# A change to a kernel

A Trainium2 kernel in Tile. Each change is traced through the code before it is run; then its result is given, and at the end why.

## The inputs

From the reference program:

~~~python
kernel_name = 'mk_conv_preact_d2_conv_nchw256_f8a961'
def setup_inputs(seed: int = 0):
    np.random.seed(seed)
    _w = jnp.asarray
    def _rec_inputs():
        import jax
        import jax.numpy as jnp
        _gk = jax.random.key(seed)
        x = -0.0002928 + 1 * jax.random.normal(jax.random.fold_in(_gk, 1), (4, 256, 64, 64), jnp.float32)
        return x
    x = _rec_inputs()
    def _L0_conv_setup():
        import jax, jax.numpy as jnp
        import numpy as np
        from jax import lax
        NUM_HEADS = 8
        HEAD_DIM = 32
        DIM = NUM_HEADS * HEAD_DIM
        SR = 2
        B, H, W = (4, 64, 64)
        key = jax.random.key(seed)
        ks = jax.random.split(key, 6)
        x = jax.random.normal(ks[0], (B, DIM, H, W), dtype=jnp.float32)
        Wq = jax.random.normal(ks[1], (DIM, DIM), dtype=jnp.float32) * (1.0 / np.sqrt(DIM))
        Wk = jax.random.normal(ks[2], (DIM, DIM, SR, SR), dtype=jnp.float32) * (1.0 / np.sqrt(DIM * SR * SR))
        Wv = jax.random.normal(ks[3], (DIM, DIM, SR, SR), dtype=jnp.float32) * (1.0 / np.sqrt(DIM * SR * SR))
        rel_h = jax.random.normal(ks[4], (1, NUM_HEADS, HEAD_DIM, 1, H // SR), dtype=jnp.float32)
        rel_w = jax.random.normal(ks[5], (1, NUM_HEADS, HEAD_DIM, W // SR, 1), dtype=jnp.float32)
        return {'x': x, 'Wq': Wq, 'Wk': Wk, 'Wv': Wv, 'rel_h': rel_h, 'rel_w': rel_w}
    _L0_conv_all = _L0_conv_setup()
    _L0_conv_in = {k: v for k, v in _L0_conv_all.items() if k in ('Wq', 'Wk', 'Wv', 'rel_h', 'rel_w', )}
    del _L0_conv_all
    def _L1_conv_setup():
        import jax, jax.numpy as jnp
        import numpy as np
        from jax import lax
        DIM = 256
        NUM_HEADS = 8
        AREA = 4
        HEAD_DIM = DIM // NUM_HEADS
        def _conv1x1(x, w, b):
            return jnp.einsum('bchw,oc->bohw', x, w) + b[None, :, None, None]
        def _dwconv7(x, w, b):
            y = lax.conv_general_dilated(x, w, window_strides=(1, 1), padding=[(3, 3), (3, 3)], dimension_numbers=('NCHW', 'OIHW', 'NCHW'), feature_group_count=x.shape[1])
            return y + b[None, :, None, None]
        key = jax.random.key(seed)
        ks = jax.random.split(key, 7)
        B, C, H, W = (4, DIM, 64, 64)
        x = jax.random.normal(ks[0], (B, C, H, W), dtype=jnp.float32)
        s = 0.02
        w_qkv = jax.random.normal(ks[1], (3 * C, C), dtype=jnp.float32) * s
        b_qkv = jnp.zeros((3 * C,), dtype=jnp.float32)
        w_pe = jax.random.normal(ks[2], (C, 1, 7, 7), dtype=jnp.float32) * s
        b_pe = jnp.zeros((C,), dtype=jnp.float32)
        w_proj = jax.random.normal(ks[3], (C, C), dtype=jnp.float32) * s
        b_proj = jnp.zeros((C,), dtype=jnp.float32)
        return {'x': x, 'w_qkv': w_qkv, 'b_qkv': b_qkv, 'w_pe': w_pe, 'b_pe': b_pe, 'w_proj': w_proj, 'b_proj': b_proj}
    _L1_conv_all = _L1_conv_setup()
    _L1_conv_in = {k: v for k, v in _L1_conv_all.items() if k in ('w_qkv', 'b_qkv', 'w_pe', 'b_pe', 'w_proj', 'b_proj', )}
    del _L1_conv_all
    return {
        "x": x,
        "L0_conv_Wq": _L0_conv_in["Wq"],
        "L0_conv_Wk": _L0_conv_in["Wk"],
        "L0_conv_Wv": _L0_conv_in["Wv"],
        "L0_conv_rel_h": _L0_conv_in["rel_h"],
        "L0_conv_rel_w": _L0_conv_in["rel_w"],
        "L1_conv_w_qkv": _L1_conv_in["w_qkv"],
        "L1_conv_b_qkv": _L1_conv_in["b_qkv"],
        "L1_conv_w_pe": _L1_conv_in["w_pe"],
        "L1_conv_b_pe": _L1_conv_in["b_pe"],
        "L1_conv_w_proj": _L1_conv_in["w_proj"],
        "L1_conv_b_proj": _L1_conv_in["b_proj"],
    }
~~~

## The kernel

This version passes the check below. Parts that the changes do not touch are left out, as marked.

~~~python
# ... lines 1 to 3 stand in the diff
from concourse import mybir
from concourse.masks import make_identity
from concourse._compat import with_exitstack
FP = mybir.dt.float32
I32 = mybir.dt.int32
AF = mybir.ActivationFunctionType
ALU = mybir.AluOpType
AX = mybir.AxisListType
P = 128
B, C, HH, WW = 4, 256, 64, 64
N = HH * WW
CT = C // P
NH, HD = 8, 32
NAREA = 4
TA = N // NAREA
RA = HH // NAREA
MK = 1024
NKT = MK // P
CH = 512
# ... lines 23 to 28 stand in the diff
EPS = 1e-5
# ... lines 30 to 36 stand in the diff
    ctx: ExitStack,
    tc: tile.TileContext,
    x: bass.AP,
    wq0: bass.AP,
    wk0: bass.AP,
    wv0: bass.AP,
    relh: bass.AP,
    relw: bass.AP,
    wqkv: bass.AP,
    bqkv: bass.AP,
    wpe: bass.AP,
# ... lines 48 to 52 left out
):
    nc = tc.nc
    V, S, G, T = nc.vector, nc.scalar, nc.gpsimd, nc.tensor
    const = ctx.enter_context(tc.tile_pool(name="const", bufs=1))
    pool = ctx.enter_context(tc.tile_pool(name="work", bufs=1))
    psum = ctx.enter_context(tc.tile_pool(name="psum", bufs=1, space=bass.MemoryType.PSUM))
    dram = ctx.enter_context(tc.tile_pool(name="dram", bufs=1, space=bass.MemoryType.DRAM))
    xv = x.rearrange("b (t p) n -> b p t n", p=P)
    ov = out.rearrange("b (t p) n -> b p t n", p=P)
    xmid = [[dram.tile([P, CT, CH], FP, name=f"xmid_{b}_{c}") for c in range(NCH)] for b in range(B)]
    vals = [[dram.tile([P, CT, CH], FP, name=f"vals_{b}_{c}") for c in range(NCH)] for b in range(B)]
    conv = [[dram.tile([P, CT, CH], FP, name=f"conv_{b}_{c}") for c in range(NCH)] for b in range(B)]
    def chunk_tile(name):
        return pool.tile([P, CT, CH], FP, tag="chunk", name=name, bufs=6)
    def load_chunk(b, c, name):
        xc = chunk_tile(f"{name}_{b}_{c}")
        nc.sync.dma_start(xc, xv[b][:, :, c * CH : (c + 1) * CH])
        return xc
    first = [load_chunk(0, c, "xs") for c in range(4)]
    wq0_sb = const.tile([P, CT, C], FP, name="wq0_sb")
    wk0_sb = const.tile([P, CT, 4, C], FP, name="wk0_sb")
    wv0_sb = const.tile([P, CT, 4, C], FP, name="wv0_sb")
    wqkv_sb = const.tile([P, CT, 3, C], FP, name="wqkv_sb")
    wp_sb = const.tile([P, CT, C], FP, name="wp_sb")
    S.dma_start(wk0_sb, wk0.rearrange("(t p) k o -> p t k o", p=P))
    S.dma_start(wv0_sb, wv0.rearrange("(t p) k o -> p t k o", p=P))
    S.dma_start(wq0_sb, wq0.rearrange("(t p) o -> p t o", p=P))
    relh_sb = const.tile([P, CT, 32], FP, name="relh_sb")
    relw_sb = const.tile([P, CT, 32], FP, name="relw_sb")
    S.dma_start(relh_sb, relh.rearrange("(t p) j -> p t j", p=P))
    S.dma_start(relw_sb, relw.rearrange("(t p) j -> p t j", p=P))
    G.dma_start(wqkv_sb, wqkv.rearrange("(t p) k o -> p t k o", p=P))
    G.dma_start(wp_sb, wproj.rearrange("(t p) o -> p t o", p=P))
    wpe_sb = const.tile([P, CT, NTAP], FP, name="wpe_sb")
    G.dma_start(wpe_sb, wpe.rearrange("(t p) k -> p t k", p=P))
    bqkv_sb = const.tile([P, 3, CT], FP, name="bqkv_sb")
    G.dma_start(bqkv_sb, bqkv.rearrange("k (t p) -> p k t", p=P))
    bpe_sb = const.tile([P, CT], FP, name="bpe_sb")
    G.dma_start(bpe_sb, bpe.rearrange("(t p) -> p t", p=P))
    bproj_sb = const.tile([P, CT], FP, name="bproj_sb")
    G.dma_start(bproj_sb, bproj.rearrange("(t p) -> p t", p=P))
    bpv_sb = const.tile([P, CT], FP, name="bpv_sb")
    V.tensor_add(bpv_sb, bpe_sb, bqkv_sb[:, 2, :])
    gmat = const.tile([P, P // 8, 8], FP, name="gmat")
    G.memset(gmat, 0.125)
    G.affine_select(
        out=gmat, in_=gmat, compare_op=ALU.is_ge, fill=0.0, base=0,
        pattern=[[-8, P // 8], [0, 8]], channel_multiplier=1,
    )
    G.affine_select(
        out=gmat, in_=gmat, compare_op=ALU.is_ge, fill=0.0, base=7,
        pattern=[[8, P // 8], [0, 8]], channel_multiplier=-1,
    )
# ... lines 106 to 112 stand in the diff
    sums = const.tile([P, 2, len(BLOCKS) * UNITS], FP, name="sums")
    def ps_pair(name):
        return psum.tile([P, 2, CH], FP, tag="s", name=name, bufs=3)
    plan = {}
# ... lines 117 to 126 stand in the diff
        made = {}
        def aggregate():
# ... lines 129 to 135 stand in the diff
        def means():
            mv, mean, dev = made["mv"], made["gmean"], made["dev"]
            ps = ps_pair(f"gm_{name}")[:, 0, :CT]
            T.matmul(ps, lhsT=gmat, rhs=mv[:, :, 0], start=True, stop=True)
            S.copy(mean, ps)
            V.tensor_sub(dev, mv[:, :, 0], mean)
            V.tensor_mul(dev, dev, dev)
            V.tensor_add(dev, dev, mv[:, :, 1])
        def variances():
            ps = ps_pair(f"gv_{name}")[:, 0, :CT]
            T.matmul(ps, lhsT=gmat, rhs=made["dev"], start=True, stop=True)
            S.activation(made["gvar"], ps, AF.Identity, bias=eps)
# ... lines 148 to 166 stand in the diff
        pairs = [ps_pair("s"), ps_pair("s")]
# ... lines 168 to 174 stand in the diff
            S.activation(p[i], pairs[i], AF.Exp, scale=SCALE)
        return p
    def weighted(unit, j, p, av):
        v = unit[3]()
        for h in range(4):
            T.matmul(
# ... lines 181 to 222 stand in the diff
        areas = {}
        seen = {}
        def look(c):
            seen[c] = first[c] if b == 0 and c < len(first) else load_chunk(b, c, "xs")
        def add_stats(c):
            for t in range(CT):
                V.bn_stats(out=stats_of(key)[:, t, c, :], in_=seen[c][:, t, :])
        taps = {}
        def load(a):
            areas[a] = [load_chunk(b, 2 * a + half, "xa") for half in range(2)]
        def make_taps(a):
            h = pool.tile([P, CT, TA], FP, tag="h", name=f"taps_{b}_{a}", bufs=3)
            taps[a] = h.rearrange("p t (u w n) -> p t u w n", u=2, w=2)
            for half, part in enumerate(areas.pop(a)):
                pixels = part.rearrange("p t (i u j w) -> p t u w i j", u=2, w=2, j=32)
                for t in range(CT):
                    for i in range(2):
                        normalize(
                            key,
# ... lines 242 to 273 stand in the diff
        plan_norm(key, prep + 4, 1)
        for a in range(NAREA):
# ... lines 276 to 287 stand in the diff
        def norm_chunk(c):
            for t in range(CT):
# ... lines 290 to 296 stand in the diff
                    T.matmul(
# ... lines 298 to 304 stand in the diff
            V.tensor_add(xcs[c], xcs[c], atts["A", b, c])
        def store_chunk(c):
            xc = xcs.pop(c)
            for t in range(CT):
                V.bn_stats(out=stats_of(("B", b))[:, t, c, :], in_=xc[:, t, :])
            nc.sync.dma_start(xmid[b][c], xc)
        for c in range(NCH):
            g = u + 2 * c
            at(g - 2, 4, lambda c=c: fetch(c))
            at(g - 1, 1, lambda c=c: norm_chunk(c))
            at(g - 1, 4, lambda c=c: make_q(c))
            at(g + 2, 4, lambda c=c: load_residual(c))
            at(g + 3, 4, lambda c=c: add_residual(c))
            at(g + 3, 5, lambda c=c: store_chunk(c))
# ... lines 319 to 327 stand in the diff
        ]
    def plan_b(b, u):
        key = ("B", b)
        hs = {}
        def load(a):
            hs[a] = pool.tile([P, CT, TA], FP, tag="h", name=f"h1_{b}_{a}", bufs=3)
            for half in range(2):
                nc.sync.dma_start(hs[a][:, :, half * CH : (half + 1) * CH], xmid[b][2 * a + half])
# ... lines 336 to 357 stand in the diff
                    T.matmul(
# ... lines 359 to 367 stand in the diff
                    T.matmul(
                        ps[:, qd, :], lhsT=wqkv_sb[:, t, 0, qd * P : (qd + 1) * P],
# ... lines 370 to 379 stand in the diff
            at(g - 5, 2, lambda a=a: norm(a))
            for qd in range(2):
                at(g - 4, 1 + 4 * qd, lambda a=a, qd=qd: make_k(a, qd))
            for half in range(2):
                at(g - 2 - half, 1, lambda a=a, half=half: make_v(a, 1 - half))
        for c in range(NCH):
            at(u + 2 * c - 1, 4, lambda c=c: make_q(c))
        rest = {}
        def load_rest(c):
            cv = chunk_tile(f"cv_{b}_{c}")
            xm = chunk_tile(f"xm_{b}_{c}")
            nc.sync.dma_start(cv, conv[b][c])
            nc.sync.dma_start(xm, xmid[b][c])
            rest[c] = cv, xm
        def add_conv(c):
            V.tensor_add(rest[c][0], rest[c][0], atts["B", b, c])
        def project(c):
            cv, xm = rest[c]
            ps = ps_pair(f"ops_{b}_{c}")
            for to in range(CT):
                for t in range(CT):
                    T.matmul(
# ... lines 402 to 409 stand in the diff
            nc.sync.dma_start(ov[b][:, :, c * CH : (c + 1) * CH], xm)
        for c in range(NCH):
# ... lines 412 to 425 stand in the diff
        ]
    def plan_values(b, c, start):
        made = {}
        def load():
            made["h"] = chunk_tile(f"hv_{b}_{c}")
            nc.sync.dma_start(made["h"], xmid[b][c])
        def norm():
            for t in range(CT):
                normalize(("B", b), made["h"][:, t, :], made["h"][:, t, :], t)
        def values():
            h = made.pop("h")
            ps = ps_pair(f"vals_ps_{b}_{c}")
            for t in range(CT):
                for tt in range(CT):
                    T.matmul(
# ... lines 441 to 446 stand in the diff
        when = int(start * NKT)
# ... lines 448 to 458 stand in the diff
                    made["v"][:, lo - top : hi - top, :],
# ... lines 460 to 482 stand in the diff
        taps = [(0, 0)] + [
# ... lines 484 to 491 stand in the diff
        u = i * UNITS
        if layer == "A":
            units += plan_a(b, u, u - UNITS)
            ends[b] = u + UNITS
# ... lines 496 to 553 stand in the diff
    ps = ps_pair("count")[0:1, 0, 0:1]
    T.matmul(ps, lhsT=least, rhs=ones[:, 0:1], start=True, stop=True)
    V.tensor_scalar(bad, ps, -1.0, float(P), ALU.mult, ALU.add)
class PairUnit:
    def __init__(self, group, qd, s):
        self.group, self.qd, self.s = group, qd, s
@with_exitstack
def general_path(
    ctx: ExitStack,
    tc: tile.TileContext,
# ... lines 564 to 576 left out
):
    nc = tc.nc
    V, S, G, T = nc.vector, nc.scalar, nc.gpsimd, nc.tensor
    const = ctx.enter_context(tc.tile_pool(name="gconst", bufs=1))
    pool = ctx.enter_context(tc.tile_pool(name="gwork", bufs=1))
    psum = ctx.enter_context(tc.tile_pool(name="gpsum", bufs=1, space=bass.MemoryType.PSUM))
    xv = x.rearrange("b (t p) n -> b p t n", p=P)
    ov = out.rearrange("b (t p) n -> b p t n", p=P)
    def load_x(b):
        tiles = []
        for a in range(NAREA):
            xt = pool.tile([P, CT, TA], FP, tag="x", name=f"x_{a}", bufs=5)
            nc.sync.dma_start(xt, xv[bass.ds(b, 1)].rearrange("o p t n -> p (o t) n")[:, :, a * TA : (a + 1) * TA])
            tiles.append(xt)
        return tiles
    wq0_sb = const.tile([P, CT, C], FP, name="wq0_sb")
    wk0_sb = const.tile([P, CT, 4, C], FP, name="wk0_sb")
    wv0_sb = const.tile([P, CT, 4, C], FP, name="wv0_sb")
    wqkv_sb = const.tile([P, CT, 3, C], FP, name="wqkv_sb")
    wp_sb = const.tile([P, CT, C], FP, name="wp_sb")
    S.dma_start(wk0_sb, wk0.rearrange("(t p) k o -> p t k o", p=P))
    S.dma_start(wv0_sb, wv0.rearrange("(t p) k o -> p t k o", p=P))
    S.dma_start(wq0_sb, wq0.rearrange("(t p) o -> p t o", p=P))
    relh_sb = const.tile([P, CT, 32], FP, name="relh_sb")
    relw_sb = const.tile([P, CT, 32], FP, name="relw_sb")
    S.dma_start(relh_sb, relh.rearrange("(t p) j -> p t j", p=P))
    S.dma_start(relw_sb, relw.rearrange("(t p) j -> p t j", p=P))
    G.dma_start(wqkv_sb, wqkv.rearrange("(t p) k o -> p t k o", p=P))
    G.dma_start(wp_sb, wproj.rearrange("(t p) o -> p t o", p=P))
    wpe_sb = const.tile([P, CT, 49], FP, name="wpe_sb")
    G.dma_start(wpe_sb, wpe.rearrange("(t p) k -> p t k", p=P))
    bqkv_sb = const.tile([P, 3, CT], FP, name="bqkv_sb")
    G.dma_start(bqkv_sb, bqkv.rearrange("k (t p) -> p k t", p=P))
    bpe_sb = const.tile([P, CT], FP, name="bpe_sb")
    G.dma_start(bpe_sb, bpe.rearrange("(t p) -> p t", p=P))
    bproj_sb = const.tile([P, CT], FP, name="bproj_sb")
    G.dma_start(bproj_sb, bproj.rearrange("(t p) -> p t", p=P))
    bv_row = const.tile([1, C], FP, name="bv_row")
    G.dma_start(bv_row, bqkv[2:3, :])
    ident = const.tile([P, P], FP, name="ident")
    make_identity(nc, ident)
    gmat = const.tile([P, P // 8, 8], FP, name="gmat")
    G.memset(gmat, 0.125)
    G.affine_select(
# ... lines 621 to 623 left out
    G.affine_select(
# ... lines 625 to 628 left out
    neghalf = const.tile([P, CT], FP, name="neghalf")
    G.memset(neghalf, -0.5)
    ones_row = const.tile([1, P], FP, name="ones_row")
    G.memset(ones_row, 1.0)
# ... lines 633 to 638 left out
    bv_bc = const.tile([P, C], FP, name="bv_bc")
    bv_ps = ps_small("bv_ps")
    T.matmul(bv_ps[:, :C], lhsT=ones_row, rhs=bv_row, start=True, stop=True)
    V.tensor_copy(bv_bc, bv_ps[:, :C])
    def stats_tile(name):
        return pool.tile([P, CT, 2 * NAREA, 6], FP, tag="st", name=name, bufs=2)
    def add_stats(st, xt, a, half):
        for t in range(CT):
            V.bn_stats(out=st[:, t, 2 * a + half, :], in_=xt[:, t, half * CH : (half + 1) * CH])
    def group_stats(st, name):
        mv = pool.tile([P, CT, 2], FP, tag="mv", name=f"mv_{name}", bufs=2)
        for t in range(CT):
            V.bn_aggr(out=mv[:, t, :], in_=st[:, t].rearrange("p c s -> p (c s)"))
        mean_ps = ps_small(f"gm_{name}")
        T.matmul(mean_ps[:, :CT], lhsT=gmat, rhs=mv[:, :, 0], start=True, stop=True)
        mean = pool.tile([P, CT], FP, tag="gmean", name=f"gmean_{name}", bufs=2)
        V.tensor_copy(mean, mean_ps[:, :CT])
        dev = pool.tile([P, CT], FP, tag="dev", name=f"dev_{name}", bufs=2)
# ... lines 657 to 661 left out
        var = pool.tile([P, CT], FP, tag="gvar", name=f"gvar_{name}", bufs=2)
        V.tensor_scalar_add(var, var_ps[:, :CT], EPS)
        rstd = pool.tile([P, CT], FP, tag="rstd", name=f"rstd_{name}", bufs=2)
# ... lines 665 to 682 left out
        tiles = pair_tiles("k", MK, 6, name)
# ... lines 684 to 687 left out
    def v_tile(name):
        v = pool.tile([P, NKT, NH // 2, 3, HD], FP, tag="v", name=name, bufs=2)
        for kt in range(NKT):
            G.memset(v[:, kt, :, 1, :], 1.0)
        return v
    def by_head_pairs(ap):
        return ap.rearrange("p (g e d) -> p g e d", e=2, d=HD)
    def spread_heads(tiles, cols, ps, bias):
        for i in range(4):
            dst = tiles[i % 2][64 * (i // 2) : 64 * (i // 2) + 32, cols]
            rows = slice(32 * i, 32 * i + 32)
# ... lines 699 to 704 left out
    def project_heads(tiles, cols, w, h, hcols, bias, name, wide=False):
        ps = ps_any(name, wide)
# ... lines 707 to 710 left out
        qt, half = n // 2, n % 2
# ... lines 712 to 724 left out
        V.tensor_reduce(u.nm, u.mx, AX.X, ALU.max, negate=True)
    def max_rows(u):
        ps = ps_small("nm_rows")
# ... lines 728 to 735 left out
    def probs(u, kt):
        s = ps_wide("s_exp")
        for i in range(2):
            rows = slice(64 * i, 64 * i + 33)
# ... lines 740 to 744 left out
        S.activation(p, s, AF.Exp, scale=SCALE)
# ... lines 746 to 752 left out
    def divide(u, av):
        rc = pool.tile([P, CH], FP, tag="rc", name="rc", bufs=2)
        for i in range(2):
            o = slice(64 * i + 32 * u.s, 64 * i + 32 * u.s + 32)
            d = slice(64 * i + 32 - 32 * u.s, 64 * i + 64 - 32 * u.s)
            V.reciprocal(rc[o, :], av[d, :])
            row = 32 * (u.s + 2 * i)
            V.tensor_mul(u.att[row : row + 32, u.qd, :], av[o, :], rc[o, :])
    def attend(groups, side):
        units = [PairUnit(g, g % 2, s) for g in range(len(groups)) for s in range(2)]
# ... lines 763 to 770 left out
        for ui, u in enumerate(units):
            nx = units[ui + 1] if ui + 1 < len(units) else None
            u.v, u.att = u.v_of(), u.att_of()
            av = psum.tile([P, CH], FP, tag="av", name="av", bufs=1)
            todo = side.get(ui, [])
            done = 0
            before = None
            for j in range(NKT):
# ... lines 779 to 790 left out
                before = p
# ... lines 792 to 798 left out
        return pool.tile([P, CT, CH], FP, tag="att", name=name, bufs=3)
    def layer0(b, xs):
        st = stats_tile(f"st0")
# ... lines 802 to 804 left out
        mean, rstd = group_stats(st, f"0")
        ks = [k_tiles(f"k0_{qd}") for qd in range(2)]
        v = v_tile(f"v0")
        for a in range(NAREA):
            h = pool.tile([P, CT, RP * WW], FP, tag="h", name=f"h_0kv_{a}", bufs=2)
            taps = h[:, :, :TA].rearrange("p t (u w n) -> p t u w n", u=2, w=2)
# ... lines 811 to 817 left out
            for qd in range(2):
# ... lines 819 to 828 left out
                for i in range(4):
                    rows = slice(32 * i, 32 * i + 32)
# ... lines 831 to 845 left out
        hs, qs, atts = {}, {}, {}
# ... lines 847 to 863 left out
        def finish(c):
            add_stats(st1, xs[c // 2], c // 2, c % 2)
        ngroups = 16
        groups = [
            lambda g=g: (qs[g], ks[g % 2], lambda: v, lambda: att_of(g // 2)) for g in range(ngroups)
        ]
        side = {u: [] for u in range(2 * ngroups)}
# ... lines 871 to 883 left out
    def layer1(b, xs, st):
        mean, rstd = group_stats(st, f"1")
        hs, qs, ks, vs, atts, pads, accs = {}, {}, {}, {}, {}, {}, {}
# ... lines 887 to 900 left out
        def make_k(a, qd, half, wide=False):
            if half == 0:
                ks[a, qd] = k_tiles(f"k1_{a}_{qd}")
            project_heads(
                ks[a, qd], slice(half * CH, (half + 1) * CH), wqkv_sb[:, :, 1, qd * P : (qd + 1) * P],
                hs[a], own(a, half * CH, CH), bqkv_sb[:, 1, qd : qd + 1],
                f"k1ps_{a}_{qd}_{half}", wide,
            )
        def make_v(a, m, wide=False):
            if m == 0:
                vs[a] = v_tile(f"v1_{a}")
            ps = ps_any(f"v1ps_{a}_{m}", wide)
            for n in range(2):
                for t in range(CT):
                    T.matmul(
                        ps[:, n * C : (n + 1) * C], lhsT=hs[a][:, t, own(a, (2 * m + n) * P, P)],
                        rhs=wqkv_sb[:, t, 2, :], start=(t == 0), stop=(t == CT - 1),
                    )
            for n in range(2):
                V.tensor_add(
                    vs[a][:, 2 * m + n, :, 0::2, :], by_head_pairs(ps[:, n * C : (n + 1) * C]),
                    by_head_pairs(bv_bc),
                )
        def make_pad(a, t):
# ... lines 925 to 928 left out
            for lo in range(r0, r1, 8):
# ... lines 930 to 938 left out
                at = lo - (a * RA - HALO)
# ... lines 940 to 944 left out
        def tap(a, n):
            dy, dx = n // 7, n % 7
            if n == 0:
                for t in range(CT):
                    accs[a, t] = pool.tile([P, TA], FP, tag=f"acc{t}", name=f"acc_{a}_{t}", bufs=1)
            src = [pads[a, t][:, dy : dy + RA, dx : dx + WW] for t in range(CT)]
            acc = [accs[a, t].rearrange("p (r w) -> p r w", w=WW) for t in range(CT)]
            w = [wpe_sb[:, t, n : n + 1] for t in range(CT)]
            if n == 0:
                V.tensor_scalar(acc[0], src[0], w[0], bpe_sb[:, 0:1], ALU.mult, ALU.add)
                S.activation(acc[1], src[1], AF.Identity, bias=bpe_sb[:, 1:2], scale=w[1])
                return
            V.scalar_tensor_tensor(acc[0], src[0], w[0], acc[0], ALU.mult, ALU.add)
            tmp = pool.tile([P, TA], FP, tag="tmp", name="tmp", bufs=2)
            S.activation(tmp.rearrange("p (r w) -> p r w", w=WW), src[1], AF.Copy, scale=w[1])
            G.tensor_tensor(accs[a, 1], accs[a, 1], tmp, ALU.add)
# ... lines 961 to 964 left out
        def finish(a, half):
            cols = slice(half * CH, (half + 1) * CH)
            for t in range(CT):
                acc = accs[a, t][:, cols]
                G.tensor_tensor(acc, acc, atts[2 * a + half][:, t, :], ALU.add)
            o = att_tile(f"o_{a}_{half}")
            for to in range(CT):
                ps = ps_small(f"ops_{a}_{half}_{to}")
                for t in range(CT):
                    T.matmul(
                        ps, lhsT=wp_sb[:, t, to * P : (to + 1) * P], rhs=accs[a, t][:, cols],
                        start=(t == 0), stop=(t == CT - 1),
                    )
                V.scalar_tensor_tensor(
                    o[:, to, :], ps, bproj_sb[:, to : to + 1], xs[a][:, to, cols], ALU.add, ALU.add
                )
            nc.sync.dma_start(
                ov[bass.ds(b, 1)].rearrange("o p t n -> p (o t) n")[:, :, a * TA + half * CH : a * TA + (half + 1) * CH], o
            )
        ngroups = 16
        groups = [
# ... lines 986 to 990 left out
        side = {u: [] for u in range(2 * ngroups)}
# ... lines 992 to 1012 left out
        for half in range(2):
# ... lines 1014 to 1018 left out
        for half in range(2):
# ... lines 1020 to 1023 left out
def two_attention_layers(tc: tile.TileContext, *args: bass.AP):
    nc = tc.nc
    with tc.tile_pool(name="verdict", bufs=1) as pool:
# ... lines 1027 to 1036 left out
):
# ... lines 1038 to 1056 left out
    args = [
        nc.dram_tensor(f"in_{k}", v.shape, mybir.dt.from_np(v.dtype), kind="ExternalInput").ap()
        for k, v in given.items()
    ]
    args.append(nc.dram_tensor("out_0", (B, C, N), FP, kind="ExternalOutput").ap())
# ... lines 1062 to 1065 left out
~~~

## The check

Each version is built for the chip and then run in the instruction-level simulator with its race detector on. The run must end, and the outputs must be finite and agree with the reference within bounds. A version can fail by a data race, a semaphore race, a deadlock, NaN or inf, wrong values, a read of memory that it has not written, or a refusal by the build. The simulator fills memory that was never written with NaN and refuses most reads of bytes that still belong to an earlier tile. Tile gives a tile its slot at its first write; tiles of one tag take their slots in the order in which the code first writes them, while other ready work may be reordered; a deadlock over slots is found when the kernel is built. The race detector takes semaphore waits and drains, with what follows from them, as order. Queue order serves between TensorE's matmuls and transposes, except in the row-tile case below; on another engine it does not order a compute instruction's write after an earlier compute instruction's read, whatever the distance. It also counts as data races, when nothing orders them, two engines on one PSUM bank and 32-partition quadrant, reads included; two matmuls from different row tiles of one tiling mode into one bank and quadrant; and two Pool instructions in which different Q7 cores both read or both write the same 16 partitions, the cores being counted from each operand's start partition. A wait on an engine's compute instruction covers its earlier compute instructions. Most reads of SBUF or PSUM bytes last written under another tensor's name are refused, padding included.

## Change 1, to the kernel above

~~~diff
--- before.py
+++ after.py
@@ -1,3 +1,4 @@
+from collections import deque
 from contextlib import ExitStack
 import concourse.bass as bass
 import concourse.tile as tile
@@ -23,6 +24,7 @@
 NCH = N // CH
 RC = CH // WW
 HALO = 3
+RH = HH // 2
 PW = WW + 2 * HALO
 RP = RA + 2 * HALO
 NTAP = 49
@@ -30,7 +32,7 @@
 SCALE = HD ** -0.5
 MAX_STEPS = [[0, 1], [2, 3], [4], [5], [6], [7], [], []]
 LIMIT = 1e25
-BLOCKS = [("A", 0), ("A", 1), ("B", 0), ("A", 2), ("B", 1), ("A", 3), ("B", 2), ("B", 3)]
+BLOCKS = [("A", 0), ("A", 1), ("A", 2), ("B", 0), ("A", 3), ("B", 1), ("B", 2), ("B", 3)]
 UNITS = 2 * NCH
 @with_exitstack
 def direct_path(
@@ -106,7 +108,7 @@
     gmat = gmat.rearrange("p g e -> p (g e)")
     neghalf = const.tile([P, CT], FP, name="neghalf")
     G.memset(neghalf, -0.5)
-    ones = const.tile([P, P], FP, name="ones")
+    ones = const.tile([P, HD], FP, name="ones")
     G.memset(ones, 1.0)
     eps = const.tile([P, 1], FP, name="eps")
     G.memset(eps, EPS)
@@ -117,10 +119,20 @@
     def at(g, j, f):
         g, j = g + int(j // NKT), int(j % NKT)
         plan.setdefault((g, j), []).append(f)
+    side = deque()
+    def advance():
+        try:
+            next(side[0])
+        except StopIteration:
+            side.popleft()
+    def need(made, key):
+        while key not in made:
+            advance()
+        return made[key]
     stats, norms = {}, {}
     def stats_of(key):
         if key not in stats:
-            stats[key] = pool.tile([P, CT, NCH, 6], FP, tag="st", name=f"st_{key[0]}{key[1]}", bufs=3)
+            stats[key] = pool.tile([P, CT, NCH, 6], FP, tag="st", name=f"st_{key[0]}{key[1]}", bufs=2)
         return stats[key]
     def plan_norm(key, g, j):
         name = f"{key[0]}{key[1]}"
@@ -129,7 +141,6 @@
             for tag, cols in (("mv", 2), ("gmean", 1), ("dev", 1), ("gvar", 1), ("rstd", 1), ("shift", 1)):
                 shape = [P, CT, cols] if cols > 1 else [P, CT]
                 made[tag] = pool.tile(shape, FP, tag=tag, name=f"{tag}_{name}", bufs=3)
-            norms[key] = made["shift"], made["rstd"]
             mv = made["mv"]
             for t in range(CT):
                 V.bn_aggr(out=mv[:, t, :], in_=stats[key][:, t].rearrange("p c s -> p (c s)"))
@@ -148,19 +159,18 @@
             G.tensor_tensor(made["rstd"], made["gvar"], neghalf, ALU.pow)
             G.tensor_tensor(made["shift"], made["gmean"], made["rstd"], ALU.mult)
             G.tensor_scalar(made["shift"], made["shift"], -1.0, None, ALU.mult)
+            norms[key] = made["shift"], made["rstd"]
         at(g, j, aggregate)
         at(g, j + 1, means)
         at(g, j + 3, variances)
     def normalize(key, dst, src, t):
         shift, rstd = norms[key]
         S.activation(dst, src, AF.Identity, bias=shift[:, t : t + 1], scale=rstd[:, t : t + 1])
-    qs, ks, vs, atts = {}, {}, {}, {}
+    qs, ks, vs, atts, dens, avs = {}, {}, {}, {}, {}, {}
     def k_tile(key):
-        ks[key] = pool.tile([P, MK], FP, tag="k", name="k_" + "_".join(map(str, key)), bufs=4)
-        return ks[key]
+        return pool.tile([P, 2, MK], FP, tag="k", name="k_" + "_".join(map(str, key)), bufs=2)
     def v_tile(key):
-        vs[key] = pool.tile([P, NKT, C], FP, tag="v", name="v_" + "_".join(map(str, key)), bufs=2)
-        return vs[key]
+        return pool.tile([P, NKT, C], FP, tag="v", name="v_" + "_".join(map(str, key)), bufs=2)
     def scores(unit, j):
         q, k = unit[1](), unit[2]()
         p = [pool.tile([P, 2, CH], FP, tag="p", name="p", bufs=13) for _ in range(2)]
@@ -168,7 +178,7 @@
         for h in range(4):
             rows = slice(HD * h, HD * h + HD)
             T.matmul(
-                pairs[h // 2][:, h % 2, :], lhsT=k[rows, j * P : (j + 1) * P], rhs=q[rows, :],
+                pairs[h // 2][:, h % 2, :], lhsT=k[rows, unit[0], j * P : (j + 1) * P], rhs=q[rows, :],
                 start=True, stop=True,
             )
         for i in range(2):
@@ -181,42 +191,37 @@
                 av[HD * h : HD * h + HD, :], lhsT=v[:, j, unit[0] * P + HD * h : unit[0] * P + HD * h + HD],
                 rhs=p[h // 2][:, h % 2, :], start=(j == 0), stop=(j == NKT - 1),
             )
-    def add_up(j, p, q, p4):
-        if j % 2:
-            G.dma_start(q[0], p[0], accum_op=ALU.add)
-        if j % 4:
-            V.tensor_add(p4[1], p4[1], p[1])
-    dens, avs = {}, {}
-    def divisors(g, n, p):
-        if n == 0:
+    def divisors(g, p, q, first, last):
+        if first:
             dens[g] = psum.tile([P, CH], FP, tag="den", name="den", bufs=1)
         for h in range(4):
             T.matmul(
-                dens[g][HD * h : HD * h + HD, :], lhsT=ones[:, :HD],
-                rhs=p[h // 2][:, h % 2, :], start=(n == 0), stop=(n == NKT // 4 - 1),
+                dens[g][HD * h : HD * h + HD, :], lhsT=ones,
+                rhs=(p[0], q[1])[h // 2][:, h % 2, :], start=first, stop=last,
             )
     def divide(g, unit):
         den_sb = pool.tile([P, CH], FP, tag="den", name="den_sb", bufs=1)
-        rb = pool.tile([P, CH], FP, tag="rb", name="rb", bufs=1)
         few = pool.tile([P, 2, CH // HD], FP, tag="few", name="few", bufs=2)
         rows = dram.tile([4, CH], FP, tag="rows", name=f"rows_{g}", bufs=4)
-        recs = dram.tile([4, CH], FP, tag="recs", name=f"recs_{g}", bufs=4)
         S.copy(den_sb, dens.pop(g))
         nc.sync.dma_start(rows, den_sb[0:P:HD, :])
         nc.sync.dma_start(few[:, 0, :], rows.rearrange("h (q n) -> (h q) n", n=CH // HD))
+        made = {}
         def reciprocals():
+            rb = made["rb"] = pool.tile([P, CH], FP, tag="rb", name="rb", bufs=1)
+            recs = dram.tile([4, CH], FP, tag="recs", name=f"recs_{g}", bufs=4)
             V.reciprocal(few[:, 1, :], few[:, 0, :])
             V.tensor_reduce(sums[:, :, g], few, AX.X, ALU.add)
             nc.sync.dma_start(recs.rearrange("h (q n) -> (h q) n", n=CH // HD), few[:, 1, :])
             for h in range(4):
                 nc.sync.dma_start(rb[HD * h : HD * h + HD, :], recs[h : h + 1, :].to_broadcast([HD, CH]))
         def multiply():
-            V.tensor_mul(unit[4]()[:, unit[0], :], avs.pop(g), rb)
-        at(g + 2, 0, reciprocals)
+            V.tensor_mul(unit[4]()[:, unit[0], :], avs.pop(g), made["rb"])
+        at(g + 1, 7, reciprocals)
         at(g + 2, 3, multiply)
     def att_of(key):
         if key not in atts:
-            atts[key] = pool.tile([P, CT, CH], FP, tag="att", name="att_" + "_".join(map(str, key)), bufs=2)
+            atts[key] = pool.tile([P, CT, CH], FP, tag="att", name="att_" + "_".join(map(str, key)), bufs=1)
         return atts[key]
     def plan_a(b, u, prep):
         key = ("A", b)
@@ -242,32 +247,42 @@
                             taps[a][:, t, i, :, P * half : P * half + P].rearrange("p w (i j) -> p w i j", j=32),
                             pixels[:, t, i], t,
                         )
-        def make_k(a, qd):
+        def make_k(a):
             if a == 0:
-                k_tile(("A", b, qd))
-            ps = ps_pair(f"k0ps_{b}_{a}_{qd}")[:, 0, :256]
-            for n in range(8):
-                t, i, w = n // 4, n // 2 % 2, n % 2
-                T.matmul(
-                    ps, lhsT=wk0_sb[:, t, 2 * i + w, qd * P : (qd + 1) * P],
-                    rhs=taps[a][:, t, i, w], start=(n == 0), stop=(n == 7),
-                )
-            S.copy(ks["A", b, qd][:, a * 256 : (a + 1) * 256], ps)
-        def add_position(qd):
-            k = ks["A", b, qd].rearrange("p (i j) -> p i j", j=32)
-            V.tensor_add(k, k, relh_sb[:, qd : qd + 1, :].to_broadcast([P, 32, 32]))
-            V.tensor_add(k, k, relw_sb[:, qd, :].unsqueeze(2).to_broadcast([P, 32, 32]))
-        def make_v(a, m):
-            if a == 0 and m == 0:
-                v_tile(key)
-            ps = ps_pair(f"v0ps_{b}_{a}_{m}")[:, 0, :C]
-            for n in range(8):
-                t, i, w = n // 4, n // 2 % 2, n % 2
-                T.matmul(
-                    ps, lhsT=taps[a][:, t, i, w, m * P : (m + 1) * P],
-                    rhs=wv0_sb[:, t, 2 * i + w, :], start=(n == 0), stop=(n == 7),
-                )
-            S.copy(vs[key][:, 2 * a + m, :], ps)
+                taps["k"] = k_tile(key)
+            k, ps = taps["k"], ps_pair(f"k0ps_{b}_{a}")
+            for qd in range(2):
+                for n in range(8):
+                    t, i, w = n // 4, n // 2 % 2, n % 2
+                    T.matmul(
+                        ps[:, qd, :256], lhsT=wk0_sb[:, t, 2 * i + w, qd * P : (qd + 1) * P],
+                        rhs=taps[a][:, t, i, w], start=(n == 0), stop=(n == 7),
+                    )
+                    if n == 3 or n == 7 and qd == 0:
+                        yield
+            S.copy(k[:, :, a * 256 : (a + 1) * 256], ps[:, :, :256])
+            if a == NAREA - 1:
+                for qd in range(2):
+                    rows = k[:, qd, :].rearrange("p (i j) -> p i j", j=32)
+                    V.tensor_add(rows, rows, relh_sb[:, qd : qd + 1, :].to_broadcast([P, 32, 32]))
+                    V.tensor_add(rows, rows, relw_sb[:, qd, :].unsqueeze(2).to_broadcast([P, 32, 32]))
+                ks[key] = k
+        def make_v(a):
+            if a == 0:
+                taps["v"] = v_tile(key)
+            v, ps = taps["v"], ps_pair(f"v0ps_{b}_{a}")
+            for m in range(2):
+                for n in range(8):
+                    t, i, w = n // 4, n // 2 % 2, n % 2
+                    T.matmul(
+                        ps[:, m, :C], lhsT=taps[a][:, t, i, w, m * P : (m + 1) * P],
+                        rhs=wv0_sb[:, t, 2 * i + w, :], start=(n == 0), stop=(n == 7),
+                    )
+                    if n == 3 or n == 7 and m == 0:
+                        yield
+            S.copy(v[:, 2 * a : 2 * a + 2, :], ps[:, :, :C])
+            if a == NAREA - 1:
+                vs[key] = v
         for c in range(NCH):
             at(prep + c // 2, 4 * (c % 2), lambda c=c: look(c))
             at(prep + c // 2, 4 * (c % 2) + 3, lambda c=c: add_stats(c))
@@ -276,12 +291,8 @@
             g = u - NAREA + a
             at(g - 1, 2, lambda a=a: load(a))
             at(g - 1, 5, lambda a=a: make_taps(a))
-            for qd in range(2):
-                at(g, 1 + 2 * qd, lambda a=a, qd=qd: make_k(a, qd))
-            for m in range(2):
-                at(g, 5 + 2 * m, lambda a=a, m=m: make_v(a, m))
-        for qd in range(2):
-            at(u - 1, 5 + qd, lambda qd=qd: add_position(qd))
+            at(g, 0, lambda a=a: make_k(a))
+            at(g, 3, lambda a=a: make_v(a))
         xcs, hqs = {}, {}
         def fetch(c):
             hqs[c] = load_chunk(b, c, "hq")
@@ -290,7 +301,7 @@
                 normalize(key, hqs[c][:, t, :], hqs[c][:, t, :], t)
         def make_q(c):
             hq = hqs.pop(c)
-            qs["A", b, c] = pool.tile([P, 2, CH], FP, tag="q", name=f"q0_{b}_{c}", bufs=2)
+            q = pool.tile([P, 2, CH], FP, tag="q", name=f"q0_{b}_{c}", bufs=2)
             ps = ps_pair(f"q0ps_{b}_{c}")
             for qd in range(2):
                 for t in range(CT):
@@ -298,7 +309,10 @@
                         ps[:, qd, :], lhsT=wq0_sb[:, t, qd * P : (qd + 1) * P], rhs=hq[:, t, :],
                         start=(t == 0), stop=(t == CT - 1),
                     )
-            S.copy(qs["A", b, c], ps)
+                if qd == 0:
+                    yield
+            S.copy(q, ps)
+            qs["A", b, c] = q
         def load_residual(c):
             xcs[c] = load_chunk(b, c, "xc")
         def add_residual(c):
@@ -319,9 +333,9 @@
         return [
             (
                 n % 2,
-                lambda n=n: qs["A", b, n // 2][:, n % 2, :],
-                lambda n=n: ks["A", b, n % 2],
-                lambda: vs[key],
+                lambda n=n: need(qs, ("A", b, n // 2))[:, n % 2, :],
+                lambda: need(ks, key),
+                lambda: need(vs, key),
                 lambda n=n: att_of(("A", b, n // 2)),
             )
             for n in range(UNITS)
@@ -336,22 +350,28 @@
         def norm(a):
             for t in range(CT):
                 normalize(key, hs[a][:, t, :], hs[a][:, t, :], t)
+        kvs = {}
         def make_k(a, qd):
-            k = k_tile(("B", b, a, qd))
-            ps = ps_pair(f"k1ps_{b}_{a}_{qd}")
+            if qd == 0:
+                kvs["k"] = k_tile(("B", b, a))
+            k, ps = kvs["k"], ps_pair(f"k1ps_{b}_{a}_{qd}")
             for half in range(2):
                 for t in range(CT):
                     T.matmul(
                         ps[:, half, :], lhsT=wqkv_sb[:, t, 1, qd * P : (qd + 1) * P],
                         rhs=hs[a][:, t, half * CH : (half + 1) * CH], start=(t == 0), stop=(t == CT - 1),
                     )
+                if half == 0:
+                    yield
             S.activation(
-                k.rearrange("p (h n) -> p h n", h=2), ps, AF.Identity, bias=bqkv_sb[:, 1, qd : qd + 1]
-            )
+                k[:, qd, :].rearrange("p (h n) -> p h n", h=2), ps, AF.Identity, bias=bqkv_sb[:, 1, qd : qd + 1]
+            )
+            if qd == 1:
+                ks["B", b, a] = k
         def make_v(a, half):
             if half == 0:
-                v_tile(("B", b, a))
-            ps = ps_pair(f"v1ps_{b}_{a}_{half}").rearrange("p k (m c) -> p (k m) c", m=2)
+                kvs["v"] = v_tile(("B", b, a))
+            v, ps = kvs["v"], ps_pair(f"v1ps_{b}_{a}_{half}").rearrange("p k (m c) -> p (k m) c", m=2)
             for m in range(4):
                 kt = 4 * half + m
                 for t in range(CT):
@@ -359,9 +379,13 @@
                         ps[:, m, :], lhsT=hs[a][:, t, kt * P : (kt + 1) * P],
                         rhs=wqkv_sb[:, t, 2, :], start=(t == 0), stop=(t == CT - 1),
                     )
-            S.copy(vs["B", b, a][:, 4 * half : 4 * half + 4, :], ps)
+                if m == 1:
+                    yield
+            S.copy(v[:, 4 * half : 4 * half + 4, :], ps)
+            if half == 1:
+                vs["B", b, a] = v
         def make_q(c):
-            qs["B", b, c] = pool.tile([P, 2, CH], FP, tag="q", name=f"q1_{b}_{c}", bufs=2)
+            q = pool.tile([P, 2, CH], FP, tag="q", name=f"q1_{b}_{c}", bufs=2)
             ps = ps_pair(f"q1ps_{b}_{c}")
             for qd in range(2):
                 for t in range(CT):
@@ -370,10 +394,11 @@
                         rhs=hs[c // 2][:, t, (c % 2) * CH : (c % 2 + 1) * CH],
                         start=(t == 0), stop=(t == CT - 1),
                     )
+                if qd == 0:
+                    yield
             for qd in range(2):
-                S.activation(
-                    qs["B", b, c][:, qd, :], ps[:, qd, :], AF.Identity, bias=bqkv_sb[:, 0, qd : qd + 1]
-                )
+                S.activation(q[:, qd, :], ps[:, qd, :], AF.Identity, bias=bqkv_sb[:, 0, qd : qd + 1])
+            qs["B", b, c] = q
         for a in range(NAREA):
             g = u + 4 * a
             at(g - 6, 3, lambda a=a: load(a))
@@ -402,8 +427,11 @@
                         ps[:, to, :], lhsT=wp_sb[:, t, to * P : (to + 1) * P], rhs=cv[:, t, :],
                         start=(t == 0), stop=(t == CT - 1),
                     )
+                if to == 0:
+                    yield
             for to in range(CT):
                 S.activation(cv[:, to, :], ps[:, to, :], AF.Identity, bias=bproj_sb[:, to : to + 1])
+            soon(1, lambda: finish(c))
         def finish(c):
             cv, xm = rest.pop(c)
             V.tensor_add(xm, xm, cv)
@@ -412,14 +440,13 @@
             g = u + 2 * c
             at(g + 3, 0, lambda c=c: load_rest(c))
             at(g + 3, 4, lambda c=c: add_conv(c))
-            at(g + 3, 7, lambda c=c: project(c))
-            at(g + 4, 1, lambda c=c: finish(c))
+            at(g + 3, 6, lambda c=c: project(c))
         return [
             (
                 n % 2,
-                lambda n=n: qs["B", b, n // 2][:, n % 2, :],
-                lambda n=n: ks["B", b, n // 4, n % 2],
-                lambda n=n: vs["B", b, n // 4],
+                lambda n=n: need(qs, ("B", b, n // 2))[:, n % 2, :],
+                lambda n=n: need(ks, ("B", b, n // 4)),
+                lambda n=n: need(vs, ("B", b, n // 4)),
                 lambda n=n: att_of(("B", b, n // 2)),
             )
             for n in range(UNITS)
@@ -441,6 +468,8 @@
                         ps[:, t, :], lhsT=wqkv_sb[:, tt, 2, t * P : (t + 1) * P], rhs=h[:, tt, :],
                         start=(tt == 0), stop=(tt == CT - 1),
                     )
+                if t == 0:
+                    yield
             for t in range(CT):
                 S.activation(h[:, t, :], ps[:, t, :], AF.Identity, bias=bqkv_sb[:, 2, t : t + 1])
             nc.sync.dma_start(vals[b][c], h)
@@ -448,11 +477,12 @@
         at(0, when, load)
         at(0, when + 5, norm)
         at(0, when + 7, values)
-    def plan_conv(b, a, t, start, pace):
+    def plan_conv(b, half, t, start, pace):
         made = {}
-        top, bottom = max(0, a * RA - HALO), min(HH, (a + 1) * RA + HALO)
+        row = half * RH
+        top, bottom = max(0, row - HALO), min(HH, row + RH + HALO)
         def load():
-            made["v"] = pool.tile([P, RP, WW], FP, tag="vin", name=f"vin_{b}_{a}_{t}", bufs=2)
+            made["v"] = pool.tile([P, RH + HALO, WW], FP, tag="vin", name=f"vin_{b}_{half}_{t}", bufs=2)
             for c in range(top // RC, (bottom - 1) // RC + 1):
                 lo, hi = max(top, c * RC), min(bottom, (c + 1) * RC)
                 nc.sync.dma_start(
@@ -460,23 +490,23 @@
                     vals[b][c][:, t, (lo - c * RC) * WW : (hi - c * RC) * WW].rearrange("p (r w) -> p r w", w=WW),
                 )
         def tap(dy, dx):
-            y0, y1 = max(0, -dy - a * RA), min(RA, HH - dy - a * RA)
+            y0, y1 = max(0, -dy - row), min(RH, HH - dy - row)
             x0, x1 = max(0, -dx), min(WW, WW - dx)
-            up = a * RA + dy - top
+            up = row + dy - top
             src = made["v"][:, y0 + up : y1 + up, x0 + dx : x1 + dx]
             n = (dy + HALO) * 7 + dx + HALO
             w = wpe_sb[:, t, n : n + 1]
             if dy == 0 and dx == 0:
-                made["acc"] = pool.tile([P, RA, WW], FP, tag="acc", name=f"acc_{b}_{a}_{t}", bufs=2)
+                made["acc"] = pool.tile([P, RH, WW], FP, tag="acc", name=f"acc_{b}_{half}_{t}", bufs=1)
                 V.tensor_scalar(made["acc"], src, w, bpv_sb[:, t : t + 1], ALU.mult, ALU.add)
             else:
                 dst = made["acc"][:, y0:y1, x0:x1]
                 V.scalar_tensor_tensor(dst, src, w, dst, ALU.mult, ALU.add)
         def store():
-            for half in range(2):
+            for c in range(RH // RC):
                 nc.sync.dma_start(
-                    conv[b][2 * a + half][:, t, :],
-                    made["acc"][:, half * RC : (half + 1) * RC, :].rearrange("p r w -> p (r w)"),
+                    conv[b][half * (RH // RC) + c][:, t, :],
+                    made["acc"][:, c * RC : (c + 1) * RC, :].rearrange("p r w -> p (r w)"),
                 )
         when = lambda units: int((start + units) * NKT)
         at(0, when(-0.9), load)
@@ -484,8 +514,8 @@
             (dy, dx) for dy in range(-HALO, HALO + 1) for dx in range(-HALO, HALO + 1) if dy or dx
         ]
         for n, (dy, dx) in enumerate(taps):
-            at(0, when(pace * n / NTAP), lambda dy=dy, dx=dx: tap(dy, dx))
-        at(0, when(pace), store)
+            at(0, when((pace - 0.3) * n / NTAP), lambda dy=dy, dx=dx: tap(dy, dx))
+        at(0, when(pace - 0.3), store)
     units = []
     ends = {}
     for i, (layer, b) in enumerate(BLOCKS):
@@ -496,58 +526,81 @@
             plan_norm(("B", b), u + UNITS + 1, 7)
         else:
             units += plan_b(b, u)
-    pace = 3.2
-    start = 0.0
+    begin, pace = 21.5, 6.3
+    start = begin
     for b in range(B):
-        start = max(start, ends[b] + 4.9)
+        assert start >= ends[b] + 5.5
         for c in range(NCH):
-            plan_values(b, c, start - 2.4 + max(0, c - 2) * pace)
-        for a in range(NAREA):
+            plan_values(b, c, start - 3.1 + 0.35 * c if c < 5 else start + 3.0 * (c - 4))
+        for half in range(2):
             for t in range(CT):
-                plan_conv(b, a, t, start, pace)
+                plan_conv(b, half, t, start, pace)
                 start += pace
+    later, now = {}, [0]
+    def soon(steps, f):
+        later.setdefault(now[0] + steps, []).append(f)
     def do(g, j):
         for f in plan.pop((g, j), []):
-            f()
+            task = f()
+            if task is not None:
+                side.append(task)
     for g, j in sorted(k for k in plan if k[0] < 0):
         do(g, j)
+        while side:
+            advance()
     engines = mybir.EngineType
     ctx.enter_context(
         tc.manual_schedule(engines={engines.PE, engines.Activation, engines.DVE, engines.Pool, engines.SP})
     )
-    before, later = None, {}
+    def sum_up(g, j, ps):
+        add = lambda i, to, j: soon(1, lambda: V.tensor_add(ps[to][i], ps[to][i], ps[j][i]))
+        fold = lambda to, j: G.dma_start(ps[to][0], ps[j][0], accum_op=ALU.add)
+        free = g + 1 < begin or g > start
+        if free:
+            if j:
+                add(0, 0, j)
+                add(1, 0, j)
+            groups = [(9, 0, 0)]
+        else:
+            if j % 2:
+                fold(j - 1, j)
+            if j == 3:
+                soon(3, lambda: fold(0, 2))
+            if j % 3:
+                add(1, j - j % 3, j)
+            groups = [(9, 0, 0), (10, 4, 3), (11, 6, 6)]
+        if j == NKT - 1:
+            for n, (step, p, q) in enumerate(groups):
+                last = n == len(groups) - 1
+                soon(step - j, lambda n=n, p=p, q=q, last=last: divisors(g, ps[p], ps[q], n == 0, last))
+            soon(step - j, lambda: divide(g, units[g]))
+    before = None
     last = len(units) * NKT
-    step = 0
-    while step < last or plan or later:
-        g, j = divmod(step, NKT)
-        if step < last:
-            p = scores(units[g], j)
+    while now[0] < last or plan or later or side:
+        g, j = divmod(now[0], NKT)
+        if now[0] < last:
+            if j == 0:
+                ps = {}
+            ps[j] = scores(units[g], j)
         do(g, j)
+        for _ in range(1 + (len(side) > 2)):
+            if side:
+                advance()
         if before is not None:
             weighted(*before)
             if j == 0:
                 avs[g - 1] = pool.tile([P, CH], FP, tag="av", name="av_sb", bufs=2)
                 S.copy(avs[g - 1], before[3])
-        if step < last:
+        before = None
+        if now[0] < last:
             if j == 0:
                 av = psum.tile([P, CH], FP, tag="av", name="av", bufs=1)
-            if j % 4 == 0:
-                four = p
-            elif j % 4 == 1:
-                later.setdefault(step + 8, []).append(lambda g=g, n=j // 4, p=four: divisors(g, n, p))
-            elif j % 4 == 3:
-                later.setdefault(step + 3, []).append(
-                    lambda p=four, q=before[2]: G.dma_start(p[0], q[0], accum_op=ALU.add)
-                )
-            if j:
-                add_up(j, p, before[2], four)
-            if j == NKT - 1:
-                later.setdefault(step + 6, []).append(lambda g=g: divide(g, units[g]))
-        before = (units[g], j, p, av) if step < last else None
-        for f in later.pop(step, []):
+            sum_up(g, j, ps)
+            before = units[g], j, ps[j], av
+        for f in later.pop(now[0], []):
             f()
-        step += 1
-    within = pool.tile([P, 2 * len(units)], FP, tag="within", name="within", bufs=1)
+        now[0] += 1
+    within = pool.tile([P, 2 * len(units)], FP, tag="p", name="within", bufs=13)
     V.tensor_scalar(within, sums.rearrange("p k g -> p (k g)"), LIMIT, None, ALU.is_le)
     least = pool.tile([P, 1], FP, tag="least", name="least", bufs=1)
     V.tensor_reduce(least, within, AX.X, ALU.min)
~~~

### Trace

1. Hunks in order.
- `deque`, `RH = 32`; `BLOCKS` now starts A0, A1, A2, B0, A3, B1, B2, B3 at u = 0, 16, 32, 48, 64, 80, 96, 112.
- `ones` shrinks to `[P, HD]`.
- `side`, `advance`, `need`: generator tasks, run lazily.
- Tag "st" 3→2 bufs; `norms[key]` is set later.
- Tag "k": `[P, 2, MK]`, 2 bufs; `k_tile` and `v_tile` no longer publish to `ks`, `vs`.
- `divisors` takes `p, q, first, last`; `rb`, `recs` move into `reciprocals`, now at (g+1, 7); "att" 2→1.
- A-layer `make_k`, `make_v`, `make_q` become generators holding a `ps_pair` across yields.
- B-layer `make_k`, `make_v(a, half)`, `make_q`, `project`, `values` become generators; `make_v` takes its tile from `kvs["v"]` and publishes at `half == 1`.
- Convolution in halves: "vin" `[P, 35, 64]` × 2, "acc" `[P, 32, 64]` × 1.
- New timing `begin, pace = 21.5, 6.3`; new `sum_up`; `within` moves to tag "p".

2. `ones`. The remaining uses are `lhsT=ones` (128 × 32, into 32 partitions of `dens[g]`) and `rhs=ones[:, 0:1]`. Both fit, and `G.memset(ones, 1.0)` writes it all.

3. Timing assert, `start >= ends[b] + 5.5`. Each b advances start by 4 × 6.3 = 25.2: 21.5, 46.7, 71.9, 97.1. The ends are 16, 32, 48, 80, giving thresholds 21.5, 37.5, 53.5, 85.5. The first is an exact equality in binary floating point. All four hold.

4. Convolution shapes. half 0: top 0, bottom 35, 35 rows. half 1: row 32, top 29, bottom 64, 35 rows; up = 3 + dy, so dy = 3 gives y1 = min(32, 29) = 29 and last row 29 + 6 = 35, the tile's size. dy = −3 gives up = 0, y0 = 0. `store` covers c = 0..3, chunks `half * 4 + c`. Half 0 needs `vals` chunks 0..4: chunk 4 is planned at start − 1.7 plus 7 steps, about start − 0.8. For b = 0, `when` = int(19.8 × 8) = 158 or so, `values` at step 165; the load is at int(20.6 × 8) = 164. That puts the read of `vals[0][4]` one step before its generator is even queued, if `when` is as printed; start − 3.1 + 1.4 = 19.8 confirms it. This is a real suspicion: a DRAM tile read traced before its writer. It is met near step 164 in program order.

5. B-layer `make_v`, order of calls. The unchanged planning line is `at(g - 2 - half, 1, lambda a=a, half=half: make_v(a, 1 - half))`. With the loop's `half = 0`, `make_v(a, 1)` is planned at (g − 2, 1). With `half = 1`, `make_v(a, 0)` is planned at (g − 3, 1). So half 0 runs first, one unit earlier, and `kvs["v"]` is allocated before half 1 uses it. `vs["B", b, a]` is published after the second. Between (g − 3, 1) and (g − 2, 1) no other area's `make_v` falls, as areas are 4 units apart. Closed by that planning line.

6. Back to step 4 with care. `plan_values(b, c, start - 3.1 + 0.35 * c ...)`: c = 4 gives 21.5 − 3.1 + 1.4 = 19.8, × 8 = 158.4, `when` = 158. `at(0, when + 7, values)` is step 165. `plan_conv(0, 0, 0, 21.5, 6.3)`: `when(-0.9)` = int(20.6 × 8) = int(164.8) = 164. `load` loops `range(top // RC, (bottom - 1) // RC + 1)` = range(0, 34 // 8 + 1) = 0..4, and for c = 4 reads `vals[0][4][:, 0, 0:192]` (lo 32, hi 35). The only writer is `nc.sync.dma_start(vals[b][c], h)` at the end of `values`. At step 165 `do` appends the generator, the first `advance` runs to the yield at `t == 0` at best, and the store is traced at step 166 or later. The read at step 164 precedes it in program order, so Tile records no read-after-write; the later store is ordered behind the read as a write-after-read. Chunk 3: 19.45 × 8 = 155.6, `values` at 162, stored at 163 if `side` is free. `make_q` for A1 (u = 16) is planned at (u + 2c − 1, 4): g = 19 step 156, g = 21 step 172, so the queue is clear around 162–163; chunk 2 (`when` 152, queued 159, done 160) is finished too. Chunk 3 is in time; chunk 4 is not.

7. Is the constant `-0.9` or the form of `when` different? `when = lambda units: int((start + units) * NKT)` and `at(0, when(-0.9), load)` are printed context, as is `when = int(start * NKT)`. In the passing code chunk 2 was stored at int((start − 2.4) × 8) + 7, about start − 1.5, before the load at start − 0.9. The new spacing of 0.35 per chunk pushes chunk 4 past the load. Other b: start 46.7, chunk 4 at 45.0 × 8 = 360 (or 359 by rounding), `values` 366–367, stored a step later at the earliest; load int(45.8 × 8) = 366. The same inversion. The three halo rows for dy = 1..3 at rows 29..31 come from DRAM never written under `vals_0_4`. How the builder treats a read of a tile with no earlier write is not printed, and the Trainium skill does not say; Tile gives a slot at first write, so a build-time complaint is possible, otherwise the simulator meets an unwritten read.

8. Half 1 loads chunks 3..7 at start + 12.6 − 0.9 = start + 11.7; chunk 7 is planned at start + 9.0 plus 8 steps. In time.

9. `sum_up`, non-free case. p[0]: fold 0←1, 2←3, 4←5, 6←7, 0←2. p[1]: 0←1, 0←2, 3←4, 3←5, 6←7. Groups (0,0), (4,3), (6,6) cover 0–3, 4–5, 6–7 for p[0] and 0–2, 3–5, 6–7 for p[1]: complete. `fold(j - 1, j)` overwrites `ps[j-1][0]` after `weighted(*before)` for j − 1 in the same step; `add` is delayed one step and its target was read earlier. `divide` is appended after the last `divisors` at the same step. In the free case `divide` comes at (g+1, 1), non-free at (g+1, 3), both before (g+1, 7).

10. Slots. "att" with one buffer: chunk c is written at (u+2c+2, 3) and (u+2c+3, 3), read at (u+2c+3, 4), and chunk c+1 first written at (u+2c+4, 3). PSUM tag "s": one held pair plus two score pairs is 3; `side` advances only its head, so one pair is held at a time. The first score pair is freed by its Exp. "st" with 2: A(b+1) is released at prep + 4, before B stats of the running block start at u + 3 and alongside the previous B stats until u + 1; three can overlap at u..u+1 only if B(b−1), A(b+1) and a third are live, and the third starts at u + 3. Tag "p": in non-free units ps[0], ps[3][1], ps[4][0], ps[6], ps[7] stay into the next unit; a tight count against 13, not closed fully, so a build deadlock stays possible. SBUF: acc unchanged in total, vin about +7 KiB, att −4 KiB, `within` −1 KiB; growth is small.

11. Weighing. The inversion in step 6 is in program order, so it holds on every schedule: `vals[0][4]` is read at step 164 and written at step 166 or later. A slot deadlock on "p" or a builder refusal would come earlier but is only possible. The forecast is a read of DRAM never written.

Verdict before the run: it reads memory that it has not written, or goes out of bounds (chance of passing: 6 in 100).

### Result

The version deadlocked.

~~~text
DeadlockException: Deadlock detected!
Tile rstd_A3_10003 (needed by I-10093, InstTensorTensor from kernel.py::159) is waiting for a slot of tag 'rstd' of pool 'work' (bufs=3); all of that tag's slots are held by rstd_B0_3554, rstd_B1_6627, rstd_B2_9542.
If the tiles on a line above must be live at the same time, raise bufs= for their tag or give some of them another tag.
  line 1115, in kernel: with tile.TileContext(nc) as tc:
~~~

## Trying a fix

The message says rstd_A3 finds all three rstd slots held by B0, B1 and B2. The new BLOCKS put A3 at u = 64, so its plan_norm runs at (52, 1). By then B0, B1 and B2 have theirs, from (17, 7), (33, 7) and (49, 7). B0 is read until norm(3) at (55, 2), B1 until (87, 2), B2 until (103, 2): four live sets. shift lives equally long, so the shared bufs=3 must become 4; keeping BLOCKS preserves the change. Separately, step 6's inversion is real: load reads vals[0][4] at step 164, while values stores it at 166. With side's queue counted, b = 1 stores at about 370 and b = 3 at about 774. Moving load to when(0), steps 373 and 776, still precedes its first tap.

~~~diff
--- before.py
+++ after.py
@@ -141,5 +141,5 @@
             for tag, cols in (("mv", 2), ("gmean", 1), ("dev", 1), ("gvar", 1), ("rstd", 1), ("shift", 1)):
                 shape = [P, CT, cols] if cols > 1 else [P, CT]
-                made[tag] = pool.tile(shape, FP, tag=tag, name=f"{tag}_{name}", bufs=3)
+                made[tag] = pool.tile(shape, FP, tag=tag, name=f"{tag}_{name}", bufs=4)
             mv = made["mv"]
             for t in range(CT):
@@ -510,5 +510,5 @@
                 )
         when = lambda units: int((start + units) * NKT)
-        at(0, when(-0.9), load)
+        at(0, when(0), load)
         taps = [(0, 0)] + [
             (dy, dx) for dy in range(-HALO, HALO + 1) for dx in range(-HALO, HALO + 1) if dy or dx
~~~

Four slots cover the peak at unit 52; at (81, 7) only B1, B2 and B3 are live. The extra tiles take a few bytes per partition. The later load follows every needed vals store and is planned ahead of the first tap of the same step. Remaining risks are the chunk tag, which reaches exactly six around step 152, the p tag, and the SBUF total. A pass is likelier than not. Chance of passing: 77 in 100.

The patched version was refused by the build.

~~~text
ValueError: Not enough space for pool "work" with 179.28125 kb per partition, max_allocated=0 in MemoryType.SB. There was 179.09375 kb per partition left
  Pool allocated at kernel.py:59
  line 1116, in kernel: two_attention_layers(tc, *args)
  line 1079, in two_attention_layers: with tc.tile_pool(name="verdict", bufs=1) as pool:
~~~

### A second try, on top of the first

The run shows that the first try's patch fell short on space; its deadlock cause is not refuted, since pool allocation failed. The message gives pool work 179.28125 kb needed against 179.09375 left, 0.1875 kb or 192 bytes too much. That is one further 32-byte slot for each of six tags, so the version before the patch filled the space exactly. Only rstd and shift live for a whole block and need four slots. mv, gmean, dev and gvar are last read in variances, three steps after aggregate, and the nearest norms, (17, 7) with (20, 1) and (49, 7) with (52, 1), are 18 steps apart. Two slots suffice for these four. The repair must pay for the two added slots within this line: minus four slots, plus two.

~~~diff
--- before.py
+++ after.py
@@ -141,5 +141,6 @@
             for tag, cols in (("mv", 2), ("gmean", 1), ("dev", 1), ("gvar", 1), ("rstd", 1), ("shift", 1)):
                 shape = [P, CT, cols] if cols > 1 else [P, CT]
-                made[tag] = pool.tile(shape, FP, tag=tag, name=f"{tag}_{name}", bufs=4)
+                bufs = 4 if tag in ("rstd", "shift") else 2
+                made[tag] = pool.tile(shape, FP, tag=tag, name=f"{tag}_{name}", bufs=bufs)
             mv = made["mv"]
             for t in range(CT):
~~~

Against the version that fitted exactly, the line now takes 64 bytes per partition less, so the pool fits. Four slots still cover B0, B1, B2 and A3, and the short-lived tags never have two norms in flight. The load at when(0) remains behind the vals stores. What stays open is a second fault after unit 52, such as a chunk or p slot, which the first deadlock would have hidden. Chance of passing: 83 in 100.

The patched version passed the check.

The run confirms that four "rstd" and "shift" slots, with two for the short-lived tags, cure the deadlock within the pool's space; it was not run on a chip. The `when(0)` hunk was never tested alone, so it is not proven, and it moves the load seven or eight steps later. Delaying `plan_norm(key, prep + 4, 1)` past B0's last read is another place.

"(52, 1)", "(17, 7)", "(33, 7)" and "(49, 7)" are `aggregate`; slots are taken in `variances`, three steps later. `mv` is last read in `means`.

## Why change 1 failed

The rule, from the message: tiles of one tag that are live together cannot outnumber its slots. Under the old order B0 ran at u = 32 and its norm was last read at (39, 2), so the peak was three.

A later release does not help under `tc.manual_schedule`: the waiting `G.tensor_tensor` holds the GpSimd queue, and the `fold` DMAs behind it feed `divisors`, so TensorE and the Exp activations likely stall ahead of `norm(a)`.

On a chip. The build stops while the instructions are being ordered, so no program exists and nothing reaches a chip.

The trace in hindsight. Step 1 recorded "`BLOCKS` now starts A0, A1, A2, B0, A3", and step 10 ("Slots") counted "att", "s", "st" and "p" only. No step visited "rstd" or "shift"; their unchanged slot count was assumed to fit the new order. Step 11 held a deadlock "only possible", and on the wrong tag.

In step 10, "released at prep + 4, before B stats of the running block start at u + 3" is false, since prep + 4 is u + 4 there; the count stays two.

Step 6 has chunk 2 done at step 160, which is false: `make_q` and chunk 1 are ahead of it in `side`, so it is done at 161, still before the load. The second fault, on chunk 4 in step 6, recounts correctly, but no run shows its effect: the failing version stopped at build, and the patched version already loads later. Step 8 holds.

To carry over. When a change reorders the blocks of a planned schedule, tabulate first write and last read for every tag whose tiles live across blocks, unchanged `bufs=` included, and compare the peak with the slot count. Do this before ranking run-time faults, since a slot deadlock is met at build. Before adding slots, sum their padded size against the space left, and take back slots from short-lived tags if it is full.
